# A change to a kernel

A Trainium2 kernel in Tile for eight cores. Each change is traced through the code before it is run; then its result is given, and at the end why.

## The inputs

From the reference program:

~~~python
kernel_name = 'mk_conv_seq_d2_conv_nchw96_r4_8a7427'
~~~

The reference program's inputs, by name, type and shape, before any split over the cores:

~~~text
x: bfloat16 [32, 24, 56, 56]
L0_conv_conv_w: bfloat16 [24, 1, 7, 7]
L0_conv_conv_b: bfloat16 [24]
L0_conv_ln_g: bfloat16 [24]
L0_conv_ln_b: bfloat16 [24]
L0_conv_w1: bfloat16 [24, 96]
L0_conv_b1: bfloat16 [96]
L0_conv_w2: bfloat16 [96, 24]
L0_conv_b2: bfloat16 [24]
L0_conv_layer_scale: bfloat16 [24, 1, 1]
L1_conv_fc1_w: bfloat16 [24, 24]
L1_conv_fc1_b: bfloat16 [24]
L1_conv_fc1_s: bfloat16 [24]
L1_conv_fc1_t: bfloat16 [24]
L1_conv_ew: bfloat16 [48, 48]
L1_conv_eb: bfloat16 [48]
L1_conv_es: bfloat16 [48]
L1_conv_et: bfloat16 [48]
L1_conv_fc2_w: bfloat16 [24, 48]
L1_conv_fc2_b: bfloat16 [24]
L1_conv_fc2_s: bfloat16 [24]
L1_conv_fc2_t: bfloat16 [24]
~~~

## The kernel

This version passes the check below.

~~~python
import contextlib
import ml_dtypes
import numpy as np
import concourse.bass as bass
from concourse import mybir
BF = mybir.dt.bfloat16
F16 = mybir.dt.float16
F32 = mybir.dt.float32
ACT = mybir.ActivationFunctionType
OP = mybir.AluOpType
EN = mybir.EngineType
AX = mybir.AxisListType
PSUM = bass.MemoryType.PSUM
BIG = 30000.0
NPOS = 7
CH = 448
NT = 7
def input_shard_spec():
    return {"x": (("core_a", "core_b", "hbm"), None, None, None)}
def _tables():
    p = np.arange(128)
    ident = np.eye(128, dtype=np.float32)
    neg = np.zeros((128, 64), np.float32)
    neg[p, p % 64] = -BIG
    tri = np.zeros((128, 128), np.float32)
    same = (p[:, None] // 64) == (p[None, :] // 64)
    tri[(p[:, None] <= p[None, :]) & same] = 1.0
    tri += 64.0 * ident
    rep = np.zeros((128, 128), np.float32)
    for b in range(4):
        for c in range(24):
            rep[c, 32 * b + c] = 1.0
    flip = np.zeros((128, 128), np.float32)
    for hf in range(2):
        for m in range(56):
            flip[64 * hf + m, 64 * hf + 55 - m] = 1.0
    cb = np.concatenate([ident, rep, flip, tri, neg], axis=1)
    blk = np.zeros((128, 4), np.float32)
    live = p % 32 < 24
    blk[p[live], p[live] // 32] = 1.0
    pad = np.zeros((128, 2), np.float32)
    pad[p % 32 == 24, 0] = 1.0
    pad[(p % 32 == 24) | (p % 32 == 25), 1] = 1.0
    cf = np.concatenate([ident, blk, pad], axis=1)
    return cb, cf
def kernel(tc, ins, outs):
    nc = tc.nc
    out = outs[0]
    cb_np, cf_np = _tables()
    cb_d = nc.inline_tensor(cb_np.astype(ml_dtypes.bfloat16), name="cbt")
    cf_d = nc.inline_tensor(cf_np.astype(np.float32), name="cft")
    zr_d = nc.inline_tensor(np.zeros((25, 400), ml_dtypes.bfloat16), name="zrt")
    q_d = nc.dram_tensor("qflat", (25 * 448,), BF)
    x = ins["x"]
    with contextlib.ExitStack() as es_:
        const = es_.enter_context(tc.tile_pool(name="const", bufs=1))
        lnst = contextlib.ExitStack()
        ln = lnst.enter_context(tc.tile_pool(name="ln", bufs=1))
        mst = es_.enter_context(tc.manual_schedule(engines={EN.PE, EN.Activation, EN.DVE, EN.Pool, EN.SP}))
        nc.sync.dma_start(out=bass.AP(q_d, 399, [[448, 24], [1, 49]]),
                          in_=ins["L0_conv_conv_w"][:, :, :, :].rearrange("c o a b -> c (o a b)"))
        nc.scalar.dma_start(out=bass.AP(q_d, 0, [[448, 25], [1, 399]]), in_=zr_d[:, 0:399])
        nc.scalar.dma_start(out=bass.AP(q_d, 11151, [[49, 1], [1, 49]]), in_=zr_d[0:1, 0:49])
        xs = ln.tile([128, 12, 4, 62], BF, name="xs")
        xsf = xs[:].rearrange("p c b w -> p (c b) w")
        nc.vector.memset(xsf[:, :, 0:3], 0.0)
        nc.vector.memset(xsf[:, :, 59:62], 0.0)
        ones = const.tile([128, 128], BF, name="ones")
        nc.vector.memset(ones[:], 1.0)
        ones1 = ones[0:1, :]
        T = ln.tile([128, 12 * 448], BF, name="T")
        for b in range(4):
            for cg in range(2):
                eng = nc.sync if cg == 0 else nc.scalar
                eng.dma_start(out=xs[64 * cg : 64 * cg + 56, :, b, 3:59],
                              in_=x[b, 12 * cg : 12 * cg + 12, :, :].rearrange("c h w -> h c w"))
        for cg in range(2):
            nc.gpsimd.dma_start(out=xs[64 * cg + 56 : 64 * cg + 64, :, :, 3:59],
                                in_=bass.AP(zr_d, 0, [[0, 8], [56, 48], [1, 56]]))
        for g in range(3):
            nc.sync.dma_start(out=T[:, g * 1792 : g * 1792 + 1736], in_=bass.AP(q_d, 35 + g * 1792, [[5376, 2], [7, 64], [1, 1736]]))
        cbias = const.tile([1, 24], BF, name="cbias")
        nc.gpsimd.dma_start(out=cbias[:], in_=ins["L0_conv_conv_b"][:].unsqueeze(0))
        cb = const.tile([128, 576], BF, name="cb")
        ident = cb[:, 0:128]
        rep = cb[:, 128:256]
        flip = cb[:, 256:384]
        tri = cb[:, 384:512]
        negI = cb[:, 512:576].unsqueeze(1).broadcast_to([128, 7, 64])
        vn = const.tile([24, 10], BF, name="vn")
        names = ["L0_conv_ln_g", "L0_conv_ln_b", "L1_conv_fc1_s", "L1_conv_fc1_b", "L1_conv_fc1_t",
                 "L1_conv_fc2_s", "L1_conv_fc2_b", "L1_conv_fc2_t", "L0_conv_layer_scale", "L0_conv_b2"]
        def load_v(i, eng):
            a = ins[names[i]]
            a = a[:, :, :].rearrange("c a b -> c (a b)") if names[i] == "L0_conv_layer_scale" else a[:].unsqueeze(1)
            eng.dma_start(out=vn[:, i : i + 1], in_=a)
        w1n = const.tile([25, 96], BF, name="w1n")
        w2n = const.tile([96, 24], BF, name="w2n")
        fc1n = const.tile([24, 24], BF, name="fc1n")
        cf = const.tile([128, 134], F32, name="cf")
        identf = cf[:, 0:128]
        blk4 = cf[:, 128:132]
        pad1 = cf[:, 132:133]
        pad2 = cf[:, 133:134]
        for i in (8, 9, 0, 1, 2, 3, 4, 5, 6, 7):
            load_v(i, nc.gpsimd)
        nc.scalar.dma_start(out=w2n[:], in_=ins["L0_conv_w2"][:, :])
        nc.scalar.dma_start(out=fc1n[:], in_=ins["L1_conv_fc1_w"][:, :])
        nc.scalar.dma_start(out=w1n[0:24, :], in_=ins["L0_conv_w1"][:, :])
        nc.scalar.dma_start(out=w1n[24:25, :], in_=ins["L0_conv_b1"][:].unsqueeze(0))
        nc.sync.dma_start(out=cb[:], in_=cb_d[:, :])
        nc.sync.dma_start(out=cf[:], in_=cf_d[:, :])
        xc = const.tile([128, 3136], BF, name="xc")
        nc.vector.memset(xc[:], 0.0)
        for b in range(4):
            nc.sync.dma_start(out=xc[32 * b : 32 * b + 24, :], in_=x[b, :, :, :].rearrange("c h w -> c (h w)"))
        ewn = const.tile([48, 48], BF, name="ewn")
        nc.sync.dma_start(out=ewn[:], in_=ins["L1_conv_ew"][:, :])
        fc2n = const.tile([24, 48], BF, name="fc2n")
        nc.sync.dma_start(out=fc2n[:], in_=ins["L1_conv_fc2_w"][:, :])
        on = const.tile([48, 3], BF, name="on")
        for i, n in enumerate(["L1_conv_eb", "L1_conv_es", "L1_conv_et"]):
            nc.sync.dma_start(out=on[:, i : i + 1], in_=ins[n][:].unsqueeze(1))
        zT = const.tile([128, 2, 14, 2, 56], F16, name="zT")
        epsv = const.tile([128, 1], F32, name="epsv")
        nc.vector.memset(epsv[:], 1e-5)
        def ztile(name, shape, dt, dst=None):
            t_ = const.tile(shape, dt, name=name)
            nc.gpsimd.memset(t_[:], 0.0)
            return t_
        halfm = const.tile([128, 16], F32, name="halfm")
        nc.gpsimd.memset(halfm[:], -0.5)
        w1p = ztile("w1p", [128, 4, 96], BF)
        rep25 = ztile("rep25", [25, 4, 32], BF)
        f1r = ztile("f1r", [24, 4, 32], BF)
        f1bd = ztile("f1bd", [128, 128], BF)
        f1T = ztile("f1T", [24, 4, 32], F32)
        er = ztile("er", [48, 3, 32], BF)
        WA = ztile("WA", [128, 2, 64], BF)
        WS = ztile("WS", [128, 2, 64], BF)
        WB = ztile("WB", [128, 2, 48], BF)
        f2r = ztile("f2r", [24, 128], BF)
        fc2p = ztile("fc2p", [112, 2, 128], BF)
        z = ln.tile([128, 2, 56, 32], F16, name="z")
        nc.gpsimd.memset(z[:, :, :, 24:32], 0.0)
        identh = const.tile([128, 128], F16, name="identh")
        nc.gpsimd.tensor_copy(out=identh[:], in_=flip)
        nc.gpsimd.tensor_copy(out=rep25[:, :, 0:25], in_=ident[0:25, 0:25].unsqueeze(1).broadcast_to([25, 4, 25]))
        nc.gpsimd.tensor_copy(out=f1r[:, :, 0:24], in_=fc1n[:].unsqueeze(1).broadcast_to([24, 4, 24]))
        V = const.tile([128, 10], F32, name="V")
        lng, lnb, f1s, f1b, f1t, f2s, f2b, f2t, lsv, b2v = [V[:, i : i + 1] for i in range(10)]
        lnbp = const.tile([128, 1], F32, name="lnbp")
        w2Tl = const.tile([24, 96], F32, name="w2Tl")
        F2h = const.tile([96, 24], F16, name="F2h")
        F2l = const.tile([96, 24], BF, name="F2l")
        vb = const.tile([128, 1], F32, name="vb")
        ybias = const.tile([128, 1], F32, name="ybias")
        obias = const.tile([128, 1], F32, name="obias")
        w2l = const.tile([96, 24], BF, name="w2l")
        def acopy(o, i, **kw):
            nc.scalar.activation(out=o, in_=i, func=ACT.Copy, **kw)
        def prep_v(pw):
            nc.tensor.matmul(pw[:, 0:10], lhsT=rep[0:24, :], rhs=vn[:], start=True, stop=True)
            nc.vector.tensor_copy(out=V[:], in_=pw[:, 0:10])
            nc.vector.tensor_tensor(out=lnbp[:], in0=lnb, in1=pad1, op=OP.add)
            nc.vector.tensor_tensor(out=vb[:], in0=lsv, in1=b2v, op=OP.mult)
        def prep_w1(pw):
            nc.tensor.matmul(pw[:, 0:96], lhsT=rep25[:].rearrange("p a b -> p (a b)"), rhs=w1n[:], start=True, stop=True)
            for b in range(4):
                acopy(w1p[32 * b : 32 * b + 32, b, :], pw[32 * b : 32 * b + 32, 0:96])
        def prep_w2(pw):
            nc.tensor.matmul(pw[0:24, 0:96], lhsT=w2n[:], rhs=ident[0:96, 0:96], start=True, stop=True)
            nc.scalar.activation(out=w2Tl[:], in_=pw[0:24, 0:96], func=ACT.Identity, scale=lsv[0:24, :])
        def prep_fc1(pw):
            nc.tensor.matmul(pw[:, 0:24], lhsT=f1r[:].rearrange("p a b -> p (a b)"), rhs=ident[0:24, 0:24], start=True, stop=True)
            for b in range(4):
                acopy(f1bd[32 * b : 32 * b + 32, 32 * b : 32 * b + 24], pw[32 * b : 32 * b + 32, 0:24])
            acopy(f1T[:, :, 0:24], pw[0:24, 0:24].unsqueeze(1).broadcast_to([24, 4, 24]))
        def prep_F2(pw):
            nc.tensor.matmul(pw[0:96, 0:24], lhsT=w2Tl[:], rhs=f1T[:, 0, 0:24], start=True, stop=True)
            nc.vector.tensor_copy(out=F2h[:], in_=pw[0:96, 0:24])
            nc.vector.tensor_tensor(out=F2l[:], in0=pw[0:96, 0:24], in1=F2h[:], op=OP.subtract)
        def prep_yb(pw):
            nc.tensor.matmul(pw[:, 0:1], lhsT=f1T[:].rearrange("p a b -> p (a b)"), rhs=vb[0:24, :], start=True, stop=True)
            nc.vector.tensor_tensor(out=ybias[:], in0=pw[:, 0:1], in1=f1b, op=OP.add)
            nc.vector.tensor_scalar(out=ybias[:], in0=ybias[:], scalar1=f1s, scalar2=f1t, op0=OP.mult, op1=OP.add)
            nc.vector.tensor_tensor(out=ybias[:], in0=ybias[:], in1=pad2, op=OP.add)
        with tc.tile_pool(name="ps1", bufs=1, space=PSUM) as ps1, \
             tc.tile_pool(name="psw", bufs=1, space=PSUM) as psw, \
             lnst:
            cps = [ps1.tile([128, 512], F32, name=f"cp{k}") for k in range(6)]
            stat = psw.tile([128, 512], F32, name="stat", tag="st")
            pw = psw.tile([128, 512], F32, name="pw", tag="pw")
            def warm(n):
                for _ in range(n):
                    nc.tensor.matmul(pw[:].rearrange("p (a b) -> p a b", a=4), lhsT=ones[:], rhs=ones[:].unsqueeze(1).broadcast_to([128, 4, 128]),
                                     start=True, stop=True)
            warm(26)
            sq0 = const.tile([1, 1], F32, name="sq0")
            nc.scalar.activation(out=sq0[:], in_=ones[0:1, 0:1], func=ACT.Sqrt)
            psum_ = ln.tile([128, 6, 112], F32, name="psum_")
            sq = ln.tile([128, 6, 4, 112], BF, name="sq")
            def conv(i, hooks={}):
                for cg in range(2):
                    nc.tensor.matmul(cps[2 * i + cg][:, 0:448], lhsT=ones1,
                                     rhs=cbias[:, 12 * cg + 4 * i : 12 * cg + 4 * i + 4].unsqueeze(2).broadcast_to([1, 4, 112]),
                                     start=True, stop=False, skip_group_check=True)
                for c4 in range(4):
                    c = 4 * i + c4
                    for dx in range(7):
                        for cg in range(2):
                            r0 = 64 * cg
                            for hf in range(2):
                                nc.tensor.matmul(
                                    cps[2 * i + cg][64 * hf : 64 * hf + 56, c4 * 112 : c4 * 112 + 112].rearrange("p (a b) -> p a b", a=2),
                                    lhsT=T[r0 : r0 + 64, c * 448 : c * 448 + 392].rearrange("p (m d) -> p d m", d=7)[:, dx, :],
                                    rhs=xs[r0 : r0 + 64, c, hf::2, dx : dx + 56],
                                    start=False, stop=(dx == 6 and c4 == 3), skip_group_check=True,
                                    tile_position=(r0, 64 * hf))
                    for f in hooks.get(c4, ()):
                        f()
                for cg in range(2):
                    bk = 2 * i + cg
                    nc.vector.tensor_reduce(out=psum_[:, bk, :], in_=cps[bk][:, 0:448].rearrange("p (c n) -> p n c", c=4), axis=AX.X, op=OP.add)
                    if bk:
                        nc.vector.tensor_tensor(out=psum_[:, 0, :], in0=psum_[:, 0, :], in1=psum_[:, bk, :], op=OP.add)
            svar = (stat[:, 128:184], pw[:, 128:184])
            def center(bk, ip):
                sl = slice(56 * ip, 56 * ip + 56)
                ob = cps[bk][:, 0:448].rearrange("p (c n) -> p c n", c=4)[:, :, sl]
                nc.tensor.matmul(ob, lhsT=ident, rhs=mh[:, sl].unsqueeze(1).broadcast_to([128, 4, 56]), start=False, stop=False, skip_group_check=True)
                nc.tensor.matmul(ob, lhsT=ident, rhs=ml[:, sl].unsqueeze(1).broadcast_to([128, 4, 56]), start=False, stop=True, skip_group_check=True)
                nc.scalar.activation(out=sq[:, bk, :, sl], in_=ob, func=ACT.Square)
            def squares(bk, ip):
                for c4 in range(4):
                    nc.tensor.matmul(svar[ip], lhsT=ident, rhs=sq[:, bk, c4, 56 * ip : 56 * ip + 56], start=(bk == 0 and c4 == 0),
                                     stop=(bk == 5 and c4 == 3), skip_group_check=True)
            def rstd(ip):
                nc.scalar.activation(out=rs[:, 56 * ip : 56 * ip + 56], in_=svar[ip], func=ACT.Sqrt, bias=epsv[:], scale=1.0 / 24)
            def scale(ip):
                r = rs[:, 56 * ip : 56 * ip + 56]
                nc.vector.reciprocal(out=r, in_=r)
                for bk in range(6):
                    c0 = 12 * (bk % 2) + 4 * (bk // 2)
                    nc.vector.tensor_tensor(
                        out=z[:, ip, :, c0 : c0 + 4].rearrange("p n c -> p c n"),
                        in0=cps[bk][:, 0:448].rearrange("p (c n) -> p c n", c=4)[:, :, 56 * ip : 56 * ip + 56],
                        in1=r.unsqueeze(1).broadcast_to([128, 4, 56]), op=OP.mult)
            def P(f):
                return lambda: f(pw)
            conv(0)
            conv(1, {3: [P(prep_v)]})
            conv(2, {0: [P(prep_w2)], 2: [P(prep_fc1)], 3: [P(prep_w1)]})
            warm(7)
            mh = ln.tile([128, 112], BF, name="mh")
            ml = ln.tile([128, 112], BF, name="ml")
            rs = ln.tile([128, 112], F32, name="rs")
            nc.vector.tensor_scalar(out=mh[:], in0=psum_[:, 0, :], scalar1=-1.0 / 24, scalar2=None, op0=OP.mult)
            nc.vector.scalar_tensor_tensor(out=ml[:], in0=psum_[:, 0, :], scalar=-1.0 / 24, in1=mh[:], op0=OP.mult, op1=OP.subtract)
            for bk in range(6):
                center(bk, 0)
                if bk:
                    squares(bk - 1, 0)
            center(0, 1)
            squares(5, 0)
            center(1, 1)
            squares(0, 1)
            rstd(0)
            scale(0)
            for bk in range(2, 6):
                center(bk, 1)
                squares(bk - 1, 1)
            squares(5, 1)
            rstd(1)
            nc.scalar.activation(out=sq0[:], in_=rs[0:1, 56:57], func=ACT.Gelu)
            scale(1)
            for ip in range(2):
                for wq in range(4):
                    n = 4 if wq < 3 else 2
                    pz = psw.tile([128, 4, 128], F32, name="pz", tag=("st", "pw")[wq % 2])
                    for k in range(n):
                        wb = wq * 4 + k
                        nc.tensor.matmul(pz[:, k, :], lhsT=z[:, ip, 4 * wb : 4 * wb + 4, :].rearrange("p a b -> p (a b)"),
                                         rhs=identh[:], start=True, stop=True)
                    zo = zT[:, ip, wq * 4 : wq * 4 + n]
                    zi = pz[:, 0:n, :].rearrange("p k (f h) -> p k f h", f=2)[:, :, :, 0:56]
                    if ip == 0 or wq % 2 == 0:
                        nc.scalar.activation(out=zo, in_=zi, func=ACT.Identity, scale=lng, bias=lnbp[:])
                    else:
                        nc.vector.tensor_scalar(out=zo, in0=zi, scalar1=lng, scalar2=lnbp[:], op0=OP.mult, op1=OP.add)
        on32 = const.tile([48, 4], F32, name="on32")
        dw = const.tile([48, 24], F32, name="dw")
        er4 = const.tile([48, 3, 4, 32], BF, name="er4")
        def prep_edges():
            nc.vector.tensor_copy(out=on32[:, 0:3], in_=on[:])
            esv = on32[:, 1:2]
            nc.vector.tensor_scalar(out=on32[:, 3:4], in0=on32[:, 0:1], scalar1=esv, scalar2=on32[:, 2:3], op0=OP.mult, op1=OP.add)
            nc.vector.tensor_tensor(out=dw[:], in0=ewn[:, 0:24], in1=ewn[:, 24:48], op=OP.subtract)
            nc.vector.tensor_scalar(out=er[:, 0, 0:24], in0=dw[:], scalar1=esv, scalar2=None, op0=OP.mult)
            nc.vector.tensor_scalar(out=er[:, 1, 0:24], in0=ewn[:, 24:48], scalar1=esv, scalar2=None, op0=OP.mult)
            nc.vector.tensor_scalar(out=er[:, 2, 0:24], in0=ewn[:, 0:24], scalar1=esv, scalar2=None, op0=OP.mult)
            nc.vector.tensor_copy(out=er[:, 0, 24:25], in_=on32[:, 3:4])
            nc.vector.tensor_tensor(out=er[:, 0, 25:26], in0=on32[:, 3:4], in1=er[:, 0, 24:25], op=OP.subtract)
            nc.vector.tensor_copy(out=er[:, 2, 24:26], in_=er[:, 0, 24:26])
            nc.vector.tensor_copy(out=er4[:], in_=er[:].unsqueeze(2).broadcast_to([48, 3, 4, 32]))
            pe = psm.tile([128, 3, 48], F32, name="pe", tag="sm")
            for kd in range(3):
                nc.tensor.matmul(pe[:, kd, :], lhsT=er4[:, kd].rearrange("p a b -> p (a b)"), rhs=ident[0:48, 0:48], start=True, stop=True)
            for kd, W in ((1, WB), (0, WA), (2, WS)):
                for b in range(4):
                    sl = slice(32 * b, 32 * b + 32)
                    nc.vector.tensor_copy(out=W[sl, b % 2, 0:48], in_=pe[sl, kd, :])
        def prep_out():
            for j in range(2):
                nc.vector.tensor_scalar(out=f2r[:, 64 * j : 64 * j + 48], in0=fc2n[:], scalar1=f2s[0:24, :], scalar2=None, op0=OP.mult)
            pf2 = psm.tile([112, 24], F32, name="pf2", tag="sm")
            nc.tensor.matmul(pf2[:], lhsT=f2r[:, 0:112], rhs=ident[0:24, 0:24], start=True, stop=True)
            for j in range(2):
                for u in range(2):
                    b = 2 * (j ^ u) + u
                    nc.vector.tensor_copy(out=fc2p[64 * j : 64 * j + 48, u, 32 * b : 32 * b + 24], in_=pf2[64 * j : 64 * j + 48, :])
            pl = psm.tile([96, 24], F32, name="pl", tag="sm")
            nc.tensor.matmul(pl[:], lhsT=w2Tl[:], rhs=identf[0:24, 0:24], start=True, stop=True)
            nc.vector.tensor_copy(out=w2l[:], in_=pl[:])
            nc.vector.tensor_scalar(out=obias[:], in0=f2s, scalar1=f2b, scalar2=f2t, op0=OP.mult, op1=OP.add)
            nc.vector.tensor_tensor(out=obias[:], in0=obias[:], in1=vb[:], op=OP.add)
        psm = es_.enter_context(tc.tile_pool(name="psm", bufs=4, space=PSUM, reuse_waits="tile"))
        psg = es_.enter_context(tc.tile_pool(name="psg", bufs=2, space=PSUM, reuse_waits="tile"))
        wk = es_.enter_context(tc.tile_pool(name="wk", bufs=2, reuse_waits="tile"))
        rcv = const.tile([128, 8, NT, CH], BF, name="rcv")
        ov = out[:, :, :, :].rearrange("(r b) c h w -> b c r (h w)", b=4)
        cc = es_.enter_context(tc.collective(replica_groups=[list(range(8))], shared_outs=[rcv[:]], sems=NT))
        offs = [0, 128, 256, 320]
        st = [dict() for _ in range(NT)]
        def wt(t, name, shape, dt, bufs=2):
            st[t][name] = wk.tile(shape, dt, name=name, bufs=bufs)
            return st[t][name]
        def hidden(t, b):
            h0 = 8 * t
            if b == 0:
                wt(t, "g", [96, 4, CH], F16, 7)
            g = st[t]["g"]
            hf, ip = b % 2, b // 2
            ph = psm.tile([96, CH], F32, name="ph", tag="sm")
            pv4 = ph[:].rearrange("p (s r k) -> p s r k", s=7, r=8)
            for wp in range(4):
                nc.tensor.matmul(pv4[:, :, :, wp::4].rearrange("p s r k -> p s k r"), lhsT=w1p[:, wp, :],
                                 rhs=zT[:, ip, :, hf, h0 : h0 + 8], start=True, stop=True, skip_group_check=True)
            nc.scalar.activation(out=g[:, b, :], in_=ph[:], func=ACT.Gelu)
        def ystage(t):
            h0 = 8 * t
            g = st[t]["g"]
            py = psm.tile([128, CH], F32, name="py", tag="sm")
            xv = xc[:, h0 * 56 : h0 * 56 + CH].rearrange("p (r s k) -> p s r k", r=8, s=7)
            nc.tensor.matmul(py[:], lhsT=f1bd[:], rhs=xv, start=True, stop=False, skip_group_check=True)
            for W in (F2h, F2l):
                for b in range(4):
                    nc.tensor.matmul(py[32 * b : 32 * b + 24, :], lhsT=W[:], rhs=g[:, b, :], start=False, stop=(W is F2l),
                                     skip_group_check=True, tile_position=(0, 32 * b))
            y32 = wt(t, "y32", [128, CH], F32, 6)
            nc.scalar.activation(out=y32[:], in_=py[:], func=ACT.Identity, scale=f1s, bias=ybias[:])
            ysq = wt(t, "ysq", [128, CH], F32)
            (nc.vector if t == 0 else nc.gpsimd).tensor_tensor(out=ysq[:], in0=y32[:], in1=y32[:], op=OP.mult)
            ybf = wt(t, "ybf", [128, CH], BF, 7)
            nc.gpsimd.tensor_copy(out=ybf[:], in_=y32[:])
        def norms(t):
            ysq = st[t]["ysq"]
            pn = psm.tile([128, 4, 4], F32, name="pn", tag="sm")
            for k in range(4):
                nc.tensor.matmul(pn[:, k, :], lhsT=ysq[:, offs[k] : offs[k] + 128], rhs=blk4, start=True, stop=True)
            n2 = wt(t, "n2", [128, 16], F32)
            nc.vector.tensor_scalar(out=n2[:], in0=pn[:].rearrange("p a b -> p (a b)"), scalar1=1e-24, scalar2=None, op0=OP.max)
        def rsq(t):
            rn = wt(t, "rn", [128, 16], F32)
            nc.gpsimd.tensor_tensor(out=rn[:], in0=st[t]["n2"][:], in1=halfm[:], op=OP.pow)
            rh = wt(t, "rh", [128, 16], BF, 7)
            nc.gpsimd.tensor_copy(out=rh[:], in_=rn[:])
            rl = wt(t, "rl", [128, 16], BF, 7)
            nc.gpsimd.tensor_tensor(out=rl[:], in0=rn[:], in1=rh[:], op=OP.subtract)
        def normed(t):
            pr = psm.tile([128, CH], F32, name="pr", tag="sm")
            for k in range(4):
                for r in (st[t]["rh"], st[t]["rl"]):
                    for b in range(4):
                        nc.tensor.matmul(pr[32 * b : 32 * b + 32, offs[k] : offs[k] + 128],
                                         lhsT=r[:, 4 * k + b : 4 * k + b + 1].broadcast_to([128, 32]), rhs=ident,
                                         start=(r is st[t]["rh"]), stop=(r is st[t]["rl"]), skip_group_check=True, tile_position=(0, 32 * b))
            xn = wt(t, "xn", [128, CH], F16)
            nc.vector.tensor_tensor(out=xn[:], in0=st[t]["y32"][:], in1=pr[:], op=OP.mult)
        def simil(t):
            xn = st[t]["xn"]
            S = [psm.tile([128, CH], F32, name=f"S{v}", tag="sm") for v in range(2)]
            for v in range(2):
                nc.tensor.matmul(S[v][:].rearrange("p (s j) -> p s j", s=NPOS), lhsT=ident, rhs=negI, start=True, stop=False, skip_group_check=True)
            for p in range(NPOS):
                for b in range(4):
                    v, u = b // 2, b % 2
                    a = xn[32 * b : 32 * b + 24, p * 64 : p * 64 + 64]
                    nc.tensor.matmul(S[v][64 * u : 64 * u + 64, p * 64 : p * 64 + 64], lhsT=a, rhs=a,
                                     start=False, stop=(p == NPOS - 1), skip_group_check=True, tile_position=(32 * b, 64 * u))
            st[t]["S"] = S
        def topk(t):
            S = st[t]["S"]
            m8 = wt(t, "m8", [128, 2, NPOS, 8], F32)
            mask = wt(t, "mask", [128, NPOS, 2, 64], BF)
            for v in range(2):
                for p in range(NPOS):
                    nc.vector.max(out=m8[:, v, p, :], in_=S[v][:, p * 64 : p * 64 + 64])
                nc.vector.tensor_tensor(out=mask[:, :, v, :], in0=S[v][:].rearrange("p (s j) -> p s j", s=NPOS),
                                        in1=m8[:, v, :, 7:8].broadcast_to([128, NPOS, 64]), op=OP.is_ge)
        def masksT(t, h):
            mask = st[t]["mask"]
            if h == 0:
                wt(t, "mTs", [128, 896], BF)
            lo_, n = 4 * h, (4 if h == 0 else 3)
            mT = psm.tile([128, n * 128], F32, name="mT", tag="sm")
            for k in range(n):
                nc.tensor.matmul(mT[:, k * 128 : k * 128 + 128], lhsT=mask[:, lo_ + k].rearrange("p a b -> p (a b)"), rhs=ident,
                                 start=True, stop=True, skip_group_check=True)
            nc.scalar.activation(out=st[t]["mTs"][:, lo_ * 128 : (lo_ + n) * 128], in_=mT[:], func=ACT.Copy)
        def ranks(t, h):
            if h == 0:
                wt(t, "rank", [128, 896], BF)
            lo_, n = 512 * h, (512 if h == 0 else 384)
            pR = psm.tile([128, n], F32, name="pR", tag="sm")
            nc.tensor.matmul(pR[:], lhsT=tri, rhs=st[t]["mTs"][:, lo_ : lo_ + n], start=True, stop=True)
            nc.scalar.activation(out=st[t]["rank"][:, lo_ : lo_ + n], in_=pR[:], func=ACT.Copy)
        def onehot(t, parts=((0, 896),)):
            OH = wt(t, "OH", [128, 8, 896], BF)
            for c0, c1 in parts:
                for k in range(8):
                    nc.vector.tensor_scalar(out=OH[:, k, c0:c1], in0=st[t]["rank"][:, c0:c1], scalar1=65.0 + k, scalar2=None, op0=OP.is_equal)
        def nodesB(t, h):
            ybf = st[t]["ybf"]
            if h == 0:
                wt(t, "Bs", [128, NPOS, 2, 48], BF)
            lo_, n = 4 * h, (4 if h == 0 else 3)
            pB = psm.tile([128, n, 96], F32, name="pB", tag="sm")
            for k in range(n):
                p = lo_ + k
                for v in range(2):
                    nc.tensor.matmul(pB[64 * v : 64 * v + 64, k, :], lhsT=ybf[64 * v : 64 * v + 64, p * 64 : p * 64 + 64],
                                     rhs=WB[64 * v : 64 * v + 64].rearrange("p a b -> p (a b)"),
                                     start=True, stop=True, skip_group_check=True, tile_position=(64 * v, 64 * v))
            nc.scalar.activation(out=st[t]["Bs"][:, lo_ : lo_ + n].rearrange("p k u o -> p (k u o)"),
                                 in_=pB[:].rearrange("p k o -> p (k o)"), func=ACT.Copy)
        def gather(t, p):
            if p == 0:
                wt(t, "H", [112, 9, 2, CH], BF)
            ybf, Bs, OH, H = st[t]["ybf"], st[t]["Bs"], st[t]["OH"], st[t]["H"]
            G = psg.tile([128, 2, 512], F32, name="G")
            for b in range(4):
                v, u = b // 2, b % 2
                j = v ^ u
                yb = ybf[64 * v : 64 * v + 64, p * 64 : p * 64 + 64].unsqueeze(1).broadcast_to([64, 8, 64])
                nc.tensor.matmul(G[64 * j : 64 * j + 64, u, :], lhsT=WA[64 * v : 64 * v + 64, u, :], rhs=yb, start=True, stop=False,
                                 skip_group_check=True, tile_position=(64 * v, 64 * j))
            for b in range(4):
                v, u = b // 2, b % 2
                j = v ^ u
                oh = OH[64 * v : 64 * v + 64, :, p * 128 + u * 64 : p * 128 + u * 64 + 64]
                nc.tensor.matmul(G[64 * j : 64 * j + 48, u, :], lhsT=Bs[64 * v : 64 * v + 64, p, u, :], rhs=oh, start=False, stop=True,
                                 skip_group_check=True, tile_position=(64 * v, 64 * j))
            nc.scalar.activation(out=H[:, 0:8, :, p * 64 : p * 64 + 64].rearrange("p k u i -> p u k i"),
                                 in_=G[0:112].rearrange("p u (k i) -> p u k i", k=8), func=ACT.Gelu)
        def selfterm(t):
            ybf, H = st[t]["ybf"], st[t]["H"]
            G = psg.tile([128, 2, 512], F32, name="G")
            for b in range(4):
                v, u = b // 2, b % 2
                j = v ^ u
                nc.tensor.matmul(G[64 * j : 64 * j + 64, u, 0:CH], lhsT=WS[64 * v : 64 * v + 64, u, :], rhs=ybf[64 * v : 64 * v + 64, :],
                                 start=True, stop=True, skip_group_check=True, tile_position=(64 * v, 64 * j))
            nc.scalar.activation(out=H[:, 8, :, :], in_=G[0:112, :, 0:CH], func=ACT.Gelu)
        def tree0(t):
            Hf = st[t]["H"][:].rearrange("p k w n -> p k (w n)")
            M4 = wt(t, "M4", [112, 4, 896], BF, 1)
            nc.vector.tensor_tensor(out=M4[:], in0=Hf[:, 0:4], in1=Hf[:, 4:8], op=OP.max)
        def tree(t):
            M4 = st[t]["M4"]
            Hf = st[t]["H"][:].rearrange("p k w n -> p k (w n)")
            nc.vector.tensor_tensor(out=M4[:, 0:2], in0=M4[:, 0:2], in1=M4[:, 2:4], op=OP.max)
            nc.vector.tensor_tensor(out=M4[:, 0], in0=M4[:, 0], in1=M4[:, 1], op=OP.max)
            HM = wt(t, "HM", [112, 2, CH], BF)
            nc.vector.tensor_tensor(out=HM[:].rearrange("p w n -> p (w n)"), in0=M4[:, 0], in1=Hf[:, 8], op=OP.max)
        def final(t):
            h0 = 8 * t
            HM, g = st[t]["HM"], st[t]["g"]
            pf = psm.tile([128, CH], F32, name="pf", tag="sm")
            pfn = pf[:].rearrange("p (r s k) -> p s r k", r=8, s=7)
            for u in range(2):
                nc.tensor.matmul(pfn, lhsT=fc2p[:, u, :], rhs=HM[:, u, :], start=(u == 0), stop=False, skip_group_check=True)
            for b in range(4):
                nc.tensor.matmul(pfn[32 * b : 32 * b + 24], lhsT=w2l[:], rhs=g[:, b, :], start=False, stop=False,
                                 skip_group_check=True, tile_position=(0, 32 * b))
            nc.tensor.matmul(pf[:], lhsT=ident, rhs=xc[:, h0 * 56 : h0 * 56 + CH], start=False, stop=True, skip_group_check=True)
            ot = wt(t, "ot", [128, CH], BF)
            nc.scalar.activation(out=ot[:], in_=pf[:], func=ACT.Identity, bias=obias[:])
        def send(t):
            h0 = 8 * t
            inc = cc.remote_dma_broadcast_einops(rcv[:, :, t, :], st[t]["ot"][:], remote_sem=cc.sems[t], repeat="R p f -> S p R f")
            cc.wait_inc(cc.sems[t], inc, acquire=[rcv[:, :, t, :]])
            for b in range(4):
                nc.sync.dma_start(out=ov[b, :, :, h0 * 56 : h0 * 56 + CH], in_=rcv[32 * b : 32 * b + 24, :, t, :])
        def ok(t):
            return 0 <= t < NT
        def hid(t, bs=range(4)):
            for b in bs:
                hidden(t, b)
        def two(f, t):
            f(t, 0)
            f(t, 1)
        hid(0, (0, 1))
        for f in (prep_F2, prep_yb):
            f(psm.tile([128, 128], F32, name="pp", tag="sm"))
        hid(0, (2, 3))
        ystage(0)
        hid(1, (0, 1))
        norms(0)
        rsq(0)
        hid(1, (2, 3))
        ystage(1)
        prep_edges()
        hid(2)
        ystage(2)
        normed(0)
        simil(0)
        topk(0)
        norms(1)
        rsq(1)
        two(nodesB, 0)
        hid(3)
        two(masksT, 0)
        norms(2)
        two(ranks, 0)
        onehot(0, ((0, 512), (512, 896)))
        rsq(2)
        ystage(3)
        normed(1)
        prep_out()
        simil(1)
        for i in range(NT + 1):
            a, x_, b_, c, d = i + 4, i + 2, i + 1, i, i - 1
            if ok(c):
                gather(c, 0)
            if ok(b_):
                topk(b_)
            if ok(a):
                hid(a, (0, 1))
            if ok(c):
                gather(c, 1)
            if ok(a):
                hid(a, (2, 3))
            if ok(x_):
                normed(x_)
            if ok(c):
                gather(c, 2)
            if ok(a):
                ystage(a)
            if ok(d):
                tree0(d)
                tree(d)
            if ok(b_):
                two(masksT, b_)
            if ok(c):
                gather(c, 3)
            if ok(b_):
                two(ranks, b_)
            if ok(a - 1) and a - 1 >= 3:
                norms(a - 1)
                rsq(a - 1)
            if ok(c):
                gather(c, 4)
            if ok(b_):
                two(nodesB, b_)
                onehot(b_)
            if ok(d):
                final(d)
                send(d)
            if ok(c):
                gather(c, 5)
            if ok(x_):
                simil(x_)
            if ok(c):
                gather(c, 6)
                selfterm(c)
~~~

## The check

Each version is built for the chip and then run in the instruction-level simulator with its race detector on. The run must end, and the outputs must be finite and agree with the reference within bounds. A version can fail by a data race, a semaphore race, a deadlock, NaN or inf, wrong values, a read of memory that it has not written, or a refusal by the build. The simulator fills memory that was never written with NaN and refuses most reads of bytes that still belong to an earlier tile. Tile gives a tile its slot at its first write; tiles of one tag take their slots in the order in which the code first writes them, while other ready work may be reordered; a deadlock over slots is found when the kernel is built. The race detector takes semaphore waits and drains, with what follows from them, as order. Queue order serves between TensorE's matmuls and transposes, except in the row-tile case below; on another engine it does not order a compute instruction's write after an earlier compute instruction's read, whatever the distance. It also counts as data races, when nothing orders them, two engines on one PSUM bank and 32-partition quadrant, reads included; two matmuls from different row tiles of one tiling mode into one bank and quadrant; and two Pool instructions in which different Q7 cores both read or both write the same 16 partitions, the cores being counted from each operand's start partition. A wait on an engine's compute instruction covers its earlier compute instructions. Most reads of SBUF or PSUM bytes last written under another tensor's name are refused, padding included.

## Change 1, to the kernel above

~~~diff
--- before.py
+++ after.py
@@ -57,10 +57,13 @@
         lnst = contextlib.ExitStack()
         ln = lnst.enter_context(tc.tile_pool(name="ln", bufs=1))
         mst = es_.enter_context(tc.manual_schedule(engines={EN.PE, EN.Activation, EN.DVE, EN.Pool, EN.SP}))
-        nc.sync.dma_start(out=bass.AP(q_d, 399, [[448, 24], [1, 49]]),
-                          in_=ins["L0_conv_conv_w"][:, :, :, :].rearrange("c o a b -> c (o a b)"))
-        nc.scalar.dma_start(out=bass.AP(q_d, 0, [[448, 25], [1, 399]]), in_=zr_d[:, 0:399])
-        nc.scalar.dma_start(out=bass.AP(q_d, 11151, [[49, 1], [1, 49]]), in_=zr_d[0:1, 0:49])
+        cw = ln.tile([24, 49], BF, name="cw")
+        nc.sync.dma_start(out=cw[:], in_=ins["L0_conv_conv_w"][:, :, :, :].rearrange("c o a b -> c (o a b)"))
+        nc.scalar.dma_start(out=bass.AP(q_d, 0, [[57, 1], [1, 57]]), in_=zr_d[0:1, 0:57])
+        qt = ln.tile([24, 7, 64], BF, name="qt")
+        nc.vector.memset(qt[:], 0.0)
+        nc.vector.tensor_copy(out=qt[:, :, 0:7], in_=cw[:].rearrange("c (a b) -> c b a", a=7))
+        nc.sync.dma_start(out=bass.AP(q_d, 57, [[448, 24], [1, 448]]), in_=qt[:].rearrange("c a b -> c (a b)"))
         xs = ln.tile([128, 12, 4, 62], BF, name="xs")
         xsf = xs[:].rearrange("p c b w -> p (c b) w")
         nc.vector.memset(xsf[:, :, 0:3], 0.0)
@@ -78,7 +81,7 @@
             nc.gpsimd.dma_start(out=xs[64 * cg + 56 : 64 * cg + 64, :, :, 3:59],
                                 in_=bass.AP(zr_d, 0, [[0, 8], [56, 48], [1, 56]]))
         for g in range(3):
-            nc.sync.dma_start(out=T[:, g * 1792 : g * 1792 + 1736], in_=bass.AP(q_d, 35 + g * 1792, [[5376, 2], [7, 64], [1, 1736]]))
+            nc.sync.dma_start(out=T[:, g * 1792 : g * 1792 + 1784], in_=bass.AP(q_d, 5 + g * 1792, [[5376, 2], [1, 64], [1, 1784]]))
         cbias = const.tile([1, 24], BF, name="cbias")
         nc.gpsimd.dma_start(out=cbias[:], in_=ins["L0_conv_conv_b"][:].unsqueeze(0))
         cb = const.tile([128, 576], BF, name="cb")
@@ -188,7 +191,7 @@
         with tc.tile_pool(name="ps1", bufs=1, space=PSUM) as ps1, \
              tc.tile_pool(name="psw", bufs=1, space=PSUM) as psw, \
              lnst:
-            cps = [ps1.tile([128, 512], F32, name=f"cp{k}") for k in range(6)]
+            cps = [ps1.tile([128, 512], F32, name=f"cp{k}", tag=f"cp{k}") for k in range(6)]
             stat = psw.tile([128, 512], F32, name="stat", tag="st")
             pw = psw.tile([128, 512], F32, name="pw", tag="pw")
             def warm(n):
@@ -213,7 +216,7 @@
                             for hf in range(2):
                                 nc.tensor.matmul(
                                     cps[2 * i + cg][64 * hf : 64 * hf + 56, c4 * 112 : c4 * 112 + 112].rearrange("p (a b) -> p a b", a=2),
-                                    lhsT=T[r0 : r0 + 64, c * 448 : c * 448 + 392].rearrange("p (m d) -> p d m", d=7)[:, dx, :],
+                                    lhsT=T[r0 : r0 + 64, (c * 7 + dx) * 64 : (c * 7 + dx) * 64 + 56],
                                     rhs=xs[r0 : r0 + 64, c, hf::2, dx : dx + 56],
                                     start=False, stop=(dx == 6 and c4 == 3), skip_group_check=True,
                                     tile_position=(r0, 64 * hf))
@@ -257,27 +260,23 @@
             rs = ln.tile([128, 112], F32, name="rs")
             nc.vector.tensor_scalar(out=mh[:], in0=psum_[:, 0, :], scalar1=-1.0 / 24, scalar2=None, op0=OP.mult)
             nc.vector.scalar_tensor_tensor(out=ml[:], in0=psum_[:, 0, :], scalar=-1.0 / 24, in1=mh[:], op0=OP.mult, op1=OP.subtract)
-            for bk in range(6):
-                center(bk, 0)
-                if bk:
-                    squares(bk - 1, 0)
-            center(0, 1)
-            squares(5, 0)
-            center(1, 1)
-            squares(0, 1)
-            rstd(0)
+            for ip in range(2):
+                for bk in range(6):
+                    center(bk, ip)
+                    if bk or ip:
+                        squares((bk - 1) % 6, ip if bk else 0)
+                    if ip == 1 and bk == 1:
+                        rstd(0)
+            squares(5, 1)
             scale(0)
-            for bk in range(2, 6):
-                center(bk, 1)
-                squares(bk - 1, 1)
-            squares(5, 1)
             rstd(1)
             nc.scalar.activation(out=sq0[:], in_=rs[0:1, 56:57], func=ACT.Gelu)
             scale(1)
             for ip in range(2):
                 for wq in range(4):
                     n = 4 if wq < 3 else 2
-                    pz = psw.tile([128, 4, 128], F32, name="pz", tag=("st", "pw")[wq % 2])
+                    pz = (psw.tile([128, 4, 128], F32, name="pz", tag=("st", "pw")[wq % 2]) if ip == 0
+                          else ps1.tile([128, 4, 128], F32, name="pz", tag=f"cp{wq}"))
                     for k in range(n):
                         wb = wq * 4 + k
                         nc.tensor.matmul(pz[:, k, :], lhsT=z[:, ip, 4 * wb : 4 * wb + 4, :].rearrange("p a b -> p (a b)"),
@@ -483,19 +482,23 @@
             nc.vector.tensor_tensor(out=M4[:, 0], in0=M4[:, 0], in1=M4[:, 1], op=OP.max)
             HM = wt(t, "HM", [112, 2, CH], BF)
             nc.vector.tensor_tensor(out=HM[:].rearrange("p w n -> p (w n)"), in0=M4[:, 0], in1=Hf[:, 8], op=OP.max)
-        def final(t):
+        def final(t, on_act):
             h0 = 8 * t
             HM, g = st[t]["HM"], st[t]["g"]
             pf = psm.tile([128, CH], F32, name="pf", tag="sm")
             pfn = pf[:].rearrange("p (r s k) -> p s r k", r=8, s=7)
+            xv = xc[:, h0 * 56 : h0 * 56 + CH]
             for u in range(2):
                 nc.tensor.matmul(pfn, lhsT=fc2p[:, u, :], rhs=HM[:, u, :], start=(u == 0), stop=False, skip_group_check=True)
             for b in range(4):
-                nc.tensor.matmul(pfn[32 * b : 32 * b + 24], lhsT=w2l[:], rhs=g[:, b, :], start=False, stop=False,
+                nc.tensor.matmul(pfn[32 * b : 32 * b + 24], lhsT=w2l[:], rhs=g[:, b, :], start=False, stop=not on_act,
                                  skip_group_check=True, tile_position=(0, 32 * b))
-            nc.tensor.matmul(pf[:], lhsT=ident, rhs=xc[:, h0 * 56 : h0 * 56 + CH], start=False, stop=True, skip_group_check=True)
             ot = wt(t, "ot", [128, CH], BF)
-            nc.scalar.activation(out=ot[:], in_=pf[:], func=ACT.Identity, bias=obias[:])
+            if on_act:
+                nc.tensor.matmul(pf[:], lhsT=ident, rhs=xv, start=False, stop=True, skip_group_check=True)
+                nc.scalar.activation(out=ot[:], in_=pf[:], func=ACT.Identity, bias=obias[:])
+            else:
+                nc.vector.scalar_tensor_tensor(out=ot[:], in0=pf[:], scalar=obias[:], in1=xv, op0=OP.add, op1=OP.add)
         def send(t):
             h0 = 8 * t
             inc = cc.remote_dma_broadcast_einops(rcv[:, :, t, :], st[t]["ot"][:], remote_sem=cc.sems[t], repeat="R p f -> S p R f")
@@ -515,32 +518,30 @@
             f(psm.tile([128, 128], F32, name="pp", tag="sm"))
         hid(0, (2, 3))
         ystage(0)
-        hid(1, (0, 1))
+        hid(1, (0,))
         norms(0)
         rsq(0)
-        hid(1, (2, 3))
+        hid(1, (1, 2, 3))
         ystage(1)
         prep_edges()
-        hid(2)
-        ystage(2)
         normed(0)
         simil(0)
         topk(0)
         norms(1)
         rsq(1)
+        hid(2)
         two(nodesB, 0)
-        hid(3)
         two(masksT, 0)
-        norms(2)
+        ystage(2)
         two(ranks, 0)
         onehot(0, ((0, 512), (512, 896)))
+        normed(1)
+        norms(2)
         rsq(2)
-        ystage(3)
-        normed(1)
+        simil(1)
         prep_out()
-        simil(1)
         for i in range(NT + 1):
-            a, x_, b_, c, d = i + 4, i + 2, i + 1, i, i - 1
+            a, x_, b_, c, d = i + 3, i + 2, i + 1, i, i - 1
             if ok(c):
                 gather(c, 0)
             if ok(b_):
@@ -566,16 +567,16 @@
                 gather(c, 3)
             if ok(b_):
                 two(ranks, b_)
-            if ok(a - 1) and a - 1 >= 3:
-                norms(a - 1)
-                rsq(a - 1)
+            if ok(a):
+                norms(a)
+                rsq(a)
             if ok(c):
                 gather(c, 4)
             if ok(b_):
                 two(nodesB, b_)
                 onehot(b_)
             if ok(d):
-                final(d)
+                final(d, not ok(a))
                 send(d)
             if ok(c):
                 gather(c, 5)
~~~

### Trace

1. The hunks, in order.
 - Conv weights: new `cw` [24,49] and `qt` [24,7,64] in pool `ln`. The three writes into DRAM `q_d` become two, at 0 and at 57.
 - `T` load: base `5 + g * 1792`, partition step 1, run 1784.
 - `cps`: explicit tags `cp0`..`cp5` in `ps1`, one slot each.
 - Conv `lhsT`: a dense 56-column slice of `T` at `(c * 7 + dx) * 64`.
 - LayerNorm loop: reordered `center`/`squares`/`rstd`/`scale`. `pz` for `ip == 1` moves to tags `cp0`..`cp3`.
 - `final`: takes `on_act`. The residual goes through VectorE when it is false.
 - Prologue and main loop: `a = i + 3`, earlier stages moved, `norms(a)` in the same trip as `ystage(a)`.

2. New operands of the weight staging. `cw` is filled by DMA with 24 rows of 49. `qt` is zeroed whole, then `qt[:, :, 0:7]` takes `"c (a b) -> c b a"`, so `qt[c, dx, dy]` is tap (dy, dx). Both copy shapes are [24,7,7], bf16, SBUF, which is legal on VectorE. The store flattens qt to 448 elements per row, matching `[[448, 24], [1, 448]]`.

3. Does the index map give a convolution? An element of `T` on partition 64j + r, column (c·7+dx)·64 + m, is q[5 + 5376j + r + (7c+dx)·64 + m]. Block (c, dx) starts at 57 + (7c+dx)·64, with 5376 = 12·448 for the upper half. The tap index is therefore k = r + m − 52. With m = 55 − h that is k = r − h + 3, the wanted dy. The smallest, r = 0 and m = 0, is k = −52, which falls at position 12 of the previous block, a zero; for the very first block it is q[5], in the zero prefix 0..56. The low side agrees.

4. The high side. r = 63, m = 55 gives k = 66, which is position 2 of the next block. Positions 0..2 there hold taps, not zeros. Only r ≥ 61 reaches k ≥ 64, and `xs` rows 56..63 of each half are zero in columns 3:59 (DMA from `zr_d`) and in the borders (the two memsets). A finite tap times zero adds nothing, so interior blocks are right.

5. What lies past the last block? Writes to `q_d`: `bass.AP(q_d, 0, [[57, 1], [1, 57]])` covers 0..56. `bass.AP(q_d, 57, [[448, 24], [1, 448]])` covers 57 to 57 + 10752 − 1 = 10808. Nothing else printed writes `q_d`, whose size is 25·448 = 11200.

 Reads for g = 2, upper half: 5 + 3584 + 5376 + 63 + 1783 = 10811. So 10809, 10810 and 10811 are inside the tensor but never written.

 Checks on the other loads: g = 0 ends at 5 + 5376 + 63 + 1783 = 7227, and g = 1 at 9019, both inside the written range. Only the third load overruns it.

6. Did the earlier code cover its tail? It wrote zeros to rows of 399 up to 24·448 + 398 = 11150, and separately `bass.AP(q_d, 11151, ...)` for 49 elements, to 11199. Its furthest read was 35 + 3584 + 5376 + 63·7 + 1735 = 11171, within that tail. The diff deletes the tail write and adds no counterpart.

7. Are those bytes merely padding nobody uses? They land on partitions 125..127 (r = 61..63) at run columns up to 1783, `T` columns to 3584 + 1783 = 5367. The conv slice for c = 11, dx = 6 is (77 + 6)·64 = 5312 to 5367 inclusive, so its final columns include them: r = 63 with m = 53, 54, 55; r = 62 with m = 54, 55; r = 61 with m = 55. The `lhsT` rows are 64:128, so these partitions join the contraction. The matching `xs` rows are zero, but NaN times zero is NaN. It would reach bank `cps[5]` in outputs m = 53..55, then the channel sums and the LayerNorm. The unwritten elements are genuinely consumed, beginning with the DMA itself.

8. LayerNorm order. For ip = 1, bk = 0 the call is `squares(5, 0)`; for bk = 1 it is `squares(0, 1)` followed by `rstd(0)`. All six banks of ip 0 have been added by then. The last `squares(5, 1)` follows the loop, then `scale(0)`, `rstd(1)`, `scale(1)`. `stat` and `pw` are separate banks, each with a single `start` matmul for its sums, so no group clears another's bits.

9. Tag reuse by `pz`. The ip 1 tiles at `cp0`..`cp3` are first written after `scale(1)`, the last reader of the `cps` tiles. The transpose also needs `z` from that same `scale(1)`. There is no cycle: VectorE's `scale(1)` waits on nothing the later transposes produce.

10. `final`. When `on_act` is false, `scalar_tensor_tensor` takes one PSUM tensor (`pf`), one SBUF tensor (`xv`) and a [128,1] scalar. The Trainium skill's PSUM page allows VectorE at most one tensor input from PSUM, which this keeps. The `fc2p` matmuls write all 128 rows of `pf`, so rows 24..31 of each group are defined, and `xc` is memset whole.

11. Pipeline. Trip i = 0: `topk(1)` follows `simil(1)`, `normed(2)` follows `rsq(2)`, `hid(3)`, `ystage(3)` and `norms(3)` run. Trip 1 has `normed(3)` after `rsq(3)`. Middle trip i = 3 builds stage 6, the last; from i = 4 `ok(a)` is false and `final` uses ScalarE. Trip 7 runs only `tree0`, `tree`, `final(6)` and `send(6)`. With two `ysq` slots, `ystage(3)` reuses that of stage 1, already read by `norms(1)`. `simil(1)` holds two of four `sm` slots while `prep_out` takes two; `topk(1)` then precedes `hid(3)` in the code.

12. Weighing. The reordering, the tags and the new `final` close on the lines above. The tail of `q_d` does not: three elements, 10809..10811, are read by the third `T` load with no writer, on every schedule. The load is met before any matmul, so the read of never-written memory precedes the NaN it would carry into `cps[5]`. If the read itself were let through, the same fault should surface as NaN. The forecast is a failure by a read of unwritten memory.

Verdict before the run: it reads memory that it has not written, or goes out of bounds (chance of passing: 6 in 100).

### Result

The version produced NaN or inf.

~~~text
concourse.bass_interp.WorkerFailure: Worker process crashed during simulation: 1 (exit code 1), 2 (exit code 1), 3 (exit code 1), 4 (exit code 1), 5 (exit code 1), 6 (exit code 1), 7 (exit code 1), 8 (exit code 1)
Worker 1 raised bass_rust.NonfiniteError: qflat has 6 nan elements, 0.002627522421524664%
(The other workers' errors are in this exception's `raised`, and on stderr.)
~~~

## Trying a fix

Step 5 found this: the third `T` load reads 10809..10811 of `qflat` unwritten. Rows r = 61, 62, 63 take 1 + 2 + 3 = 6 such elements; 6 of 128·1784 is the printed percentage. Zeros must be supplied there, because step 7's slice uses those columns.

~~~diff
--- before.py
+++ after.py
@@ -61,4 +61,5 @@
         nc.sync.dma_start(out=cw[:], in_=ins["L0_conv_conv_w"][:, :, :, :].rearrange("c o a b -> c (o a b)"))
         nc.scalar.dma_start(out=bass.AP(q_d, 0, [[57, 1], [1, 57]]), in_=zr_d[0:1, 0:57])
+        nc.scalar.dma_start(out=bass.AP(q_d, 10809, [[57, 1], [1, 57]]), in_=zr_d[0:1, 0:57])
         qt = ln.tile([24, 7, 64], BF, name="qt")
         nc.vector.memset(qt[:], 0.0)
~~~

The added write covers 10809..10865, inside the 11200 elements and beyond the furthest read, 10811. It starts just after the `qt` store ends, so the writes are disjoint and the third load gains one dependency. No tile or slot is added. The remaining risk is a later fault that the early stop hid, in the `pz` tags, the new `final` or the shortened prologue; their slots and orders appear to close. Chance of passing: 88 in 100.

The patched version passed the check.

The run confirms that the zeros at 10809..10865 were the only repair the simulator check needed; the patched version was not run on a chip. The patch cures the fault, since every element the third load reads now has a writer. "Zeros must be supplied there" was too strict: any finite value would do, since the matching `xs` rows are zero. It gives up a part of the change: `q_d` takes three writes again instead of two. The other hunks passed only together, so none is proven alone.

## Why change 1 failed

Under this check, every element of a bf16 DRAM scratch such as `q_d` that a load names needs a writer, even where its value meets a zero row. The rule that unwritten memory holds NaN comes from the check. In the first kernel, the 25 rows of 399 zeros and the write at 11151 protected this tail.

A finite leftover there adds nothing. A NaN or inf leftover in DRAM would spread; nothing printed shows one (not run). On a chip, as far as the code shows, the result would depend on what those three elements held.

The trace in hindsight. The cause was right; the run labels it NaN, which step 12 gave only as the alternative to a refused read. Step 5 decided it, and its recount holds. Step 12's "three elements" are the distinct addresses; step 7's six (r, m) pairs count the places in `T` where they land.

False in step 12 is the order that it sets up, with the unwritten read as the failure and NaN as what follows "If the read itself were let through". The simulator reported the NaN in `qflat`, the load's source, so `cps[5]` was never needed. Step 12's "The load is met before any matmul" holds only in code order: `warm(26)` needs `ones`, not `T`, so nothing makes its matmuls wait for the load.

The recounts in steps 3, 4 and 6 hold. Steps 8 to 11 found no fault; the patched version, which differs from the failing one only by the added zero write, bears out that finding.

To carry over. When a change re-lays a DRAM scratch and drops its padding writes, compare the elements that each load reads with the elements written, the gaps between writes and the last element included. Do this even where the overrun lands on rows that are multiplied by zero.
